# Attention scores from split float32r queries and keys, with pre-scaled query weights

A Trainium2 kernel in raw Bass, reviewed for correctness before it was run.

## The reference

~~~python
import numpy as np
import jax
import jax.numpy as jnp
def _softmax(x, axis=-1):
    return jax.nn.softmax(x, axis=axis)
def _gelu(x):
    return jax.nn.gelu(x, approximate=True)
def _silu(x):
    return jax.nn.silu(x)
def _sigmoid(x):
    return jax.nn.sigmoid(x)
def _layernorm(x, axis=-1, eps=1e-05):
    m = jnp.mean(x, axis=axis, keepdims=True)
    v = jnp.var(x, axis=axis, keepdims=True)
    return (x - m) / jnp.sqrt(v + eps)
def _scatter_add(tgt, idx, src, axis=0):
    return tgt.at[idx].add(src)
def _segment_sum(src, seg, n):
    return jax.ops.segment_sum(src, seg, n)
kernel_name = 'mk_macaron_d1_jaxref_r8_bf0d4b'
def setup_inputs(seed: int=0):
    np.random.seed(seed)
    _w = jnp.asarray
    def _L0_attn_setup():
        import jax, jax.numpy as jnp
        import numpy as np
        DIM = 128
        HEADS = 16
        HEAD_DIM = 64
        WINDOW = 64
        key = jax.random.key(seed)
        ks = jax.random.split(key, 9)
        s = lambda fan_in: 1.0 / np.sqrt(fan_in)
        x = jax.random.normal(ks[0], (2, 256, DIM), dtype=jnp.float32)
        W1 = jax.random.uniform(ks[1], (DIM, DIM), jnp.float32, -s(DIM), s(DIM))
        b1 = jax.random.uniform(ks[2], (DIM,), jnp.float32, -s(DIM), s(DIM))
        W2 = jax.random.uniform(ks[3], (DIM, DIM), jnp.float32, -s(DIM), s(DIM))
        b2 = jax.random.uniform(ks[4], (DIM,), jnp.float32, -s(DIM), s(DIM))
        Wg = jax.random.uniform(ks[5], (3 * HEADS * HEAD_DIM, DIM), jnp.float32, -s(DIM), s(DIM))
        bg = jax.random.uniform(ks[6], (3 * HEADS * HEAD_DIM,), jnp.float32, -s(DIM), s(DIM))
        Wo = jax.random.uniform(ks[7], (DIM, HEADS * HEAD_DIM), jnp.float32, -s(HEADS * HEAD_DIM), s(HEADS * HEAD_DIM))
        bo = jax.random.uniform(ks[8], (DIM,), jnp.float32, -s(HEADS * HEAD_DIM), s(HEADS * HEAD_DIM))
        return {'x': x, 'W1': W1, 'b1': b1, 'W2': W2, 'b2': b2, 'Wg': Wg, 'bg': bg, 'Wo': Wo, 'bo': bo}
    _L0_attn_in = _L0_attn_setup()
    def _L0_ffn_setup():
        import jax, jax.numpy as jnp
        import numpy as np
        DIM = 128
        HIDDEN = 384
        SCALE = 1.0 / 127.0
        def _dequant(w_int, dtype):
            return w_int.astype(dtype) * jnp.asarray(SCALE, dtype)
        key = jax.random.key(seed)
        k_x, k_g, k_u, k_d = jax.random.split(key, 4)
        x = jax.random.normal(k_x, (4, 256, DIM), dtype=jnp.float32)
        w_gate = jax.random.randint(k_g, (HIDDEN, DIM), -127, 128, dtype=jnp.int32)
        w_up = jax.random.randint(k_u, (HIDDEN, DIM), -127, 128, dtype=jnp.int32)
        w_down = jax.random.randint(k_d, (DIM, HIDDEN), -127, 128, dtype=jnp.int32)
        return {'x': x, 'w_gate': w_gate, 'w_up': w_up, 'w_down': w_down}
    _L0_ffn_in = _L0_ffn_setup()
    _d = {'L0_attn_x': _L0_attn_in['x'], 'L0_attn_W1': _L0_attn_in['W1'], 'L0_attn_b1': _L0_attn_in['b1'], 'L0_attn_W2': _L0_attn_in['W2'], 'L0_attn_b2': _L0_attn_in['b2'], 'L0_attn_Wg': _L0_attn_in['Wg'], 'L0_attn_bg': _L0_attn_in['bg'], 'L0_attn_Wo': _L0_attn_in['Wo'], 'L0_attn_bo': _L0_attn_in['bo'], 'L0_ffn_w_gate': _L0_ffn_in['w_gate'], 'L0_ffn_w_up': _L0_ffn_in['w_up'], 'L0_ffn_w_down': _L0_ffn_in['w_down']}
    _x0 = _d['L0_attn_x']
    _d['L0_attn_x'] = jax.random.normal(jax.random.fold_in(jax.random.key(seed), 1), (4, 1024, 128), dtype=_x0.dtype)
    del _x0
    return _d
def reference(L0_attn_x, L0_attn_W1, L0_attn_b1, L0_attn_W2, L0_attn_b2, L0_attn_Wg, L0_attn_bg, L0_attn_Wo, L0_attn_bo, L0_ffn_w_gate, L0_ffn_w_up, L0_ffn_w_down):
    def _L0_attn_ref(x, W1, b1, W2, b2, Wg, bg, Wo, bo):
        import jax, jax.numpy as jnp
        import numpy as np
        DIM = 128
        HEADS = 16
        HEAD_DIM = 64
        WINDOW = 64
        b, n, _ = x.shape
        h = jax.nn.silu(x @ W1.T + b1) @ W2.T + b2
        qkv = h @ Wg.T + bg
        q, k, v = jnp.split(qkv, 3, axis=-1)
        reshape = lambda t: t.reshape(b, n, HEADS, HEAD_DIM).transpose(0, 2, 1, 3)
        q, k, v = (reshape(q), reshape(k), reshape(v))
        dots = jnp.einsum('bhid,bhjd->bhij', q, k) * HEAD_DIM ** (-0.5)
        i = jnp.arange(n)[:, None]
        j = jnp.arange(n)[None, :]
        mask = j >= i + WINDOW
        dots = jnp.where(mask, -jnp.inf, dots)
        attn = jax.nn.softmax(dots, axis=-1)
        out = jnp.einsum('bhij,bhjd->bhid', attn, v)
        out = out.transpose(0, 2, 1, 3).reshape(b, n, HEADS * HEAD_DIM)
        return out @ Wo.T + bo
    def _L0_ffn_ref(x, w_gate, w_up, w_down):
        import jax, jax.numpy as jnp
        import numpy as np
        DIM = 128
        HIDDEN = 384
        SCALE = 1.0 / 127.0
        def _dequant(w_int, dtype):
            return w_int.astype(dtype) * jnp.asarray(SCALE, dtype)
        wg = _dequant(w_gate, x.dtype)
        wu = _dequant(w_up, x.dtype)
        wd = _dequant(w_down, x.dtype)
        gate = jnp.einsum('bsd,hd->bsh', x, wg)
        up = jnp.einsum('bsd,hd->bsh', x, wu)
        h = jax.nn.silu(gate) * up
        return jnp.einsum('bsh,dh->bsd', h, wd)
    x = L0_attn_x
    x = x + 0.5 * _L0_ffn_ref(_layernorm(x, axis=-1), L0_ffn_w_gate, L0_ffn_w_up, L0_ffn_w_down)
    x = x + _L0_attn_ref(_layernorm(x, axis=-1), L0_attn_W1, L0_attn_b1, L0_attn_W2, L0_attn_b2, L0_attn_Wg, L0_attn_bg, L0_attn_Wo, L0_attn_bo)
    x = x + 0.5 * _L0_ffn_ref(_layernorm(x, axis=-1), L0_ffn_w_gate, L0_ffn_w_up, L0_ffn_w_down)
    return x
_drawn_inputs = setup_inputs
def setup_inputs(seed=0):
    import zlib
    import numpy as np
    out = dict(_drawn_inputs(seed))
    spreads = {}
    factors = {'L0_attn_W1': 8.0,
     'L0_attn_b1': 8.0,
     'L0_attn_W2': 8.0,
     'L0_attn_b2': 8.0,
     'L0_attn_Wg': 8.0,
     'L0_attn_bg': 8.0,
     'L0_attn_Wo': 8.0,
     'L0_attn_bo': 8.0}
    for name, (base, spread) in spreads.items():
        noise = np.random.default_rng([zlib.crc32(name.encode()), seed]).standard_normal(out[name].shape)
        drawn = base * np.exp(spread * noise) if base else spread * noise
        out[name] = jnp.asarray(drawn.astype(out[name].dtype))
    for name, factor in factors.items():
        out[name] = (out[name] * factor).astype(out[name].dtype)
    return out
~~~

## The kernel before

This version passed the check below.

~~~python
from contextlib import ExitStack
import concourse.bass as bass
from concourse import mybir
F32 = mybir.dt.float32
F32R = mybir.dt.float32r
BF16 = mybir.dt.bfloat16
I32 = mybir.dt.int32
ALU = mybir.AluOpType
ACT = mybir.ActivationFunctionType
AX = mybir.AxisListType
P = 128
BANK = 512
MASKED = -3.0e38
EPS = 1e-5
class Tally:
    def __init__(self, sem, events, step=1):
        self.sem, self.events, self.step = sem, list(events), step
        self.per_pass = len(self.events) * step
    def after(self, event, turn):
        return (turn + 1) * self.per_pass + (self.events.index(event) + 1) * self.step
    def before(self, event, turn):
        return turn * self.per_pass + (self.events.index(event) + 1) * self.step
def macaron(nc, x, w1t, b1, w2t, b2, wqkvt, bqk, bv, wot, bo, wgatet, wupt, wdownt, out):
    TOK, D = x.shape
    BATCH, N = 4, TOK // 4
    DH, WINDOW = 64, 64
    PAIRS = wot.shape[0] // P
    TURNS = BATCH * PAIRS
    HID = wgatet.shape[1]
    HB = HID // P
    FS = 1.0 / 127.0
    CH = 512
    CHUNKS = TOK // CH
    CT = CH // P
    assert D == P and N == 1024 and CH == BANK
    STEPS = N // P
    width = [min(c * P + P + WINDOW, N) for c in range(STEPS)]
    blocks = [-(-w // P) for w in width]
    groups = [-(-2 * n // 4) for n in blocks]
    T_LAG, PV_LAG = 2, 3
    HEADS = "AB"
    SCORE = (0, 2)
    TRANSPOSED = (4, 5)
    ATTEND = 6
    MISC = 7
    JOBS = {0: ["k0"], 1: ["o2", "q0"], 2: ["k1"], 3: ["o3", "q1"], 4: ["v0"], 5: ["o0"], 6: ["v1"], 7: ["o1"]}
    JOB_ORDER = [(c, job) for c in range(STEPS) for job in JOBS[c]]
    T_BANK = {"ln1": 1, "ln2": 7}
    DOWN = 0
    WORK = 7
    def mask_pieces(c):
        lo, hi = c * P + WINDOW, width[c]
        cuts = [lo] + [b for b in (BANK,) if lo < b < hi] + [hi]
        return [(a // BANK, a % BANK, a - lo, b - a) for a, b in zip(cuts, cuts[1:])]
    with ExitStack() as ctx:
        def sb(name, shape, dt=F32):
            return ctx.enter_context(nc.sbuf_tensor(name, shape, dt))
        def sem(name):
            return ctx.enter_context(nc.semaphore(name))
        ident = sb("ident", [P, P])
        ident16 = sb("ident16", [P, P], BF16)
        mask16 = sb("mask16", [P, P], BF16)
        w1_sb = sb("w1_sb", [P, P])
        w2_sb = sb("w2_sb", [P, P])
        b1_sb = sb("b1_sb", [P, 1])
        b2_sb = sb("b2_sb", [P, 1])
        bqk_sb = sb("bqk_sb", [P, PAIRS, 2])
        bv_sb = sb("bv_sb", [P, PAIRS])
        bo_row = sb("bo_row", [1, P])
        ones_row = sb("ones_row", [1, P])
        bo_all = sb("bo_all", [P, P])
        wo_sb = sb("wo_sb", [P, PAIRS, P])
        wff = sb("wff", [P, 2 * HB, P], F32R)
        wdn = sb("wdn", [P, HB, P])
        xres = sb("xres", [P, TOK // P * D])
        h_sb = sb("h_sb", [P, TOK])
        probs = {(c, h): sb(f"probs{c}{h}", [P, blocks[c] * P]) for c in range(STEPS) for h in range(2)}
        probst = [sb(f"probst{k}", [P, 2 * STEPS, P]) for k in range(2)]
        negmax = sb("negmax", [P, STEPS, 2])
        sums = sb("sums", [P, STEPS, 2])
        recips = sb("recips", [P, STEPS, 2])
        qt = [sb(f"qt{r}", [P, N]) for r in range(2)]
        kt = [sb(f"kt{r}", [P, N]) for r in range(2)]
        vs = [sb(f"vs{r}", [P, STEPS, P]) for r in range(2)]
        attn = sb("attn", [P, STEPS, P])
        hslot = [sb(f"hslot{r}", [P, N]) for r in range(2)]
        wslot = [sb(f"wslot{r}", [P, 3, P]) for r in range(2)]
        bslot = [sb(f"bslot{r}", [P, 2]) for r in range(2)]
        LNS = ["ln1", "ln2"]
        xn = {ln: sb(f"xn_{ln}", [P, CT, D]) for ln in LNS}
        stats = {ln: sb(f"stats_{ln}", [P, CT, 6]) for ln in LNS}
        mv = {ln: sb(f"mv_{ln}", [P, CT, 2]) for ln in LNS}
        rstd = {ln: sb(f"rstd_{ln}", [P, CT]) for ln in LNS}
        veps = {ln: sb(f"veps_{ln}", [P, CT]) for ln in LNS}
        mhalf = sb("mhalf", [P, CT])
        xth = sb("xth", [P, 2, CH], F32R)
        gated = sb("gated", [P, HB, CH])
        hidden = sb("hidden", [P, HB, CH])
        x2t = sb("x2t", [P, CH])
        y1 = sb("y1", [P, CH])
        iload = sb("iload", [P, 3 * HID], I32)
        bvx = probst[0][:, 0:PAIRS, :]
        banks = ctx.enter_context(nc.psum_tensor("banks", [P, 8, BANK], F32))
        ints_loaded = sem("ints_loaded")
        x_loaded = sem("x_loaded")
        loaded = sem("loaded")
        consts = sem("consts")
        weights_ready = sem("weights_ready")
        gp_const = sem("gp_const")
        zeroed = sem("zeroed")
        bq_scaled = sem("bq_scaled")
        bvx_ready = sem("bvx_ready")
        bo_done = sem("bo_done")
        stored = sem("stored")
        idle = sem("idle")
        class Phase:
            pass
        def phase(name, lns):
            t = Phase()
            T = lambda n, ev, step=1: Tally(sem(f"{name}_{n}"), ev, step)
            t.stat = {ln: T(f"stat_{ln}", [f"{s}{k}" for s in "sa" for k in range(CT)]) for ln in lns}
            t.rstd = {ln: T(f"rstd_{ln}", ["e", "r"]) for ln in lns}
            t.norm = {ln: T(f"norm_{ln}", ["n"]) for ln in lns}
            t.tr = {ln: T(f"tr_{ln}", ["t"]) for ln in lns}
            t.copied = {ln: T(f"copied_{ln}", ["c"]) for ln in lns}
            t.xlo = T("xlo", ["l"])
            t.gu = T("gu", [f"g{j}" for j in range(HB)] + [f"u{j}" for j in range(HB)])
            t.silu = T("silu", [f"g{j}" for j in range(HB)])
            t.hid = T("hid", [f"h{j}" for j in range(HB)])
            t.down = T("down", ["d"])
            t.x1 = T("x1", ["x"])
            t.biased = T("biased", ["b"])
            t.m1 = T("m1", ["m"])
            t.y1 = T("y1", ["y"])
            t.m2 = T("m2", ["m"])
            t.h = T("h", ["h"])
            return t
        pa, pd = phase("a", LNS), phase("d", LNS[:1])
        T = lambda n, ev, step=1: Tally(sem(n), ev, step)
        by_head = [f"{c}{h}" for c in range(STEPS) for h in HEADS]
        scored = T("scored", by_head)
        maxed = T("maxed", by_head)
        exped = T("exped", by_head)
        inverted = T("inverted", range(STEPS))
        normed = T("normed", by_head)
        turned = T("turned", [(c, g) for c in range(STEPS) for g in range(groups[c])])
        taken = [T("taken_vector", [(c, g) for c in range(STEPS) for g in range(0, groups[c], 2)]),
                 T("taken_scalar", [(c, g) for c in range(STEPS) for g in range(1, groups[c], 2)])]
        attended = T("attended", range(STEPS))
        attn_out = T("attn_out", range(STEPS))
        proj = T("proj", ["k0", "q0", "k1", "q1", "v0", "v1"])
        qk_done = T("qk_done", ["k0", "q0", "k1", "q1"])
        v_done = T("v_done", ["v0", "v1"])
        wo_done = T("wo_done", ["o0", "o1", "o2", "o3"])
        wo_added = T("wo_added", ["o0", "o1", "o2", "o3"])
        slots = T("slots", ["h", "w", "b"], 16)
        credits = {
            "sync": [slots],
            "vector": [maxed, inverted, taken[0], v_done, wo_added],
            "scalar": [exped, taken[1], attn_out, qk_done],
            "tensor": [scored, turned, attended, proj, wo_done],
            "gpsimd": [normed],
        }
        for t in (pa, pd):
            credits["vector"] += [*t.stat.values(), *t.norm.values(), t.xlo, t.hid, t.x1]
            credits["gpsimd"] += [*t.rstd.values(), t.biased]
            credits["tensor"] += [*t.tr.values(), t.gu, t.down, t.m1, t.m2]
            credits["scalar"] += [*t.copied.values(), t.silu, t.y1, t.h]
        def give_credits(eng, name):
            for t in credits[name]:
                eng.sem_inc(t.sem, t.per_pass)
        def half(h):
            return slice(DH * h, DH * h + DH)
        def back(i, c, lag):
            return (i, c - lag) if c >= lag else (i - 1, c - lag + STEPS)
        def job_turn(job, c, i):
            return i + 1 if job[0] in "kqv" else i - 1 if job in ("o2", "o3") else i
        block = ctx.enter_context(nc.Block())
        @block.sync
        def _(sp):
            give_credits(sp, "sync")
            for dst, src in ((iload[:, 0:HID], wgatet), (iload[:, HID:2 * HID], wupt),
                             (iload[:, 2 * HID:3 * HID].rearrange("p (j n) -> p j n", j=HB), wdownt.rearrange("(j p) n -> p j n", p=P))):
                sp.dma_start(dst, src).then_inc(ints_loaded, 16)
            x_src = x.rearrange("(k p) d -> p k d", p=P)
            resident = xres[:].rearrange("p (k d) -> p k d", d=D)
            half_tiles = TOK // P // 2
            for k in range(2):
                tiles = slice(k * half_tiles, (k + 1) * half_tiles)
                sp.dma_start(resident[:, tiles, :], x_src[:, tiles, :]).then_inc(x_loaded, 16)
            for dst, src in (
                (w1_sb[:], w1t), (w2_sb[:], w2t), (b1_sb[:], b1), (b2_sb[:], b2),
                (bqk_sb[:], bqk.rearrange("p (g t) -> p g t", t=2)), (bv_sb[:], bv),
                (wo_sb[:], wot.rearrange("(g p) n -> p g n", p=P)), (bo_row[:], bo),
            ):
                sp.dma_start(dst, src).then_inc(loaded, 16)
            w_src = wqkvt.rearrange("p (t g n) -> p t g n", t=3, n=P)
            def load_slots(n, r):
                h_at = sp.snap((n // PAIRS) * N) if not isinstance(n, int) else 0
                g_at = sp.snap(n % PAIRS) if not isinstance(n, int) else n
                if not isinstance(n, int):
                    sp.wait_ge(proj.sem, proj.after("v1", n - 2))
                    sp.wait_ge(qk_done.sem, qk_done.after("q1", n - 2))
                if not (isinstance(n, int) and n == 0):
                    sp.wait_ge(slots.sem, slots.after("b", n - 1))
                sp.dma_start(hslot[r][:], h_sb[:, bass.ds(h_at, N)]).then_inc(slots.sem, 16)
                sp.dma_start(wslot[r][:].unsqueeze(2), w_src[:, :, bass.ds(g_at, 1), :]).then_inc(slots.sem, 16)
                sp.dma_start(bslot[r][:].unsqueeze(1), bqk_sb[:, bass.ds(g_at, 1), :]).then_inc(slots.sem, 16)
            sp.wait_ge(bq_scaled, 1)
            sp.wait_ge(pa.h.sem, pa.h.after("h", N // CH - 1))
            load_slots(0, 0)
            load_slots(1, 1)
            sp.wait_ge(pa.h.sem, pa.h.after("h", CHUNKS - 1))
            with sp.Fori(0, TURNS // 2 - 1) as i:
                load_slots(i * 2 + 2, 0)
                load_slots(i * 2 + 3, 1)
            out_dst = out.rearrange("(k p) d -> p k d", p=P)
            with sp.Fori(0, CHUNKS) as t:
                at = sp.snap(t * CT)
                sp.wait_ge(pd.x1.sem, pd.x1.after("x", t))
                sp.dma_start(out_dst[:, bass.ds(at, CT), :], resident[:, bass.ds(at, CT), :]).then_inc(stored, 16)
            sp.wait_ge(stored, 16 * CHUNKS)
        @block.gpsimd
        def _(pool):
            give_credits(pool, "gpsimd")
            nc.gpsimd.memset(ident[:], 0.0).then_inc(gp_const, 1)
            nc.gpsimd.memset(mask16[:], 0.0).then_inc(gp_const, 1)
            nc.gpsimd.memset(mhalf[:], -0.5).then_inc(gp_const, 1)
            pool.wait_ge(gp_const, 3)
            nc.gpsimd.affine_select(out=ident[:], in_=ident[:], compare_op=ALU.not_equal, fill=1.0, base=0,
                                    pattern=[[-1, P]], channel_multiplier=1).then_inc(gp_const, 1)
            nc.gpsimd.affine_select(out=mask16[:], in_=mask16[:], compare_op=ALU.is_ge, fill=MASKED, base=-1,
                                    pattern=[[-1, P]], channel_multiplier=1).then_inc(gp_const, 1)
            pool.wait_ge(gp_const, 5)
            nc.gpsimd.tensor_copy(ident16[:], ident[:]).then_inc(gp_const, 1)
            pool.wait_ge(gp_const, 6)
            def rstd_of(t, ln, turn):
                pool.wait_ge(t.stat[ln].sem, t.stat[ln].after(f"a{CT - 1}", turn))
                pool.sem_inc(idle, 1)
                nc.gpsimd.tensor_scalar(veps[ln][:], mv[ln][:, :, 1], EPS, None, ALU.add).then_inc(t.rstd[ln].sem, 1)
                pool.wait_ge(t.rstd[ln].sem, t.rstd[ln].after("e", turn))
                nc.gpsimd.tensor_tensor(rstd[ln][:], veps[ln][:], mhalf[:], ALU.pow).then_inc(t.rstd[ln].sem, 1)
            def add_bias(turn, at):
                pool.wait_ge(pa.norm["ln2"].sem, pa.norm["ln2"].after("n", turn))
                here = xres[:, bass.ds(at, CT * D)].rearrange("p (k d) -> p k d", d=D)
                nc.gpsimd.tensor_tensor(here, here, bo_all[:].unsqueeze(1).to_broadcast([P, CT, P]), ALU.add).then_inc(pa.biased.sem, 1)
            rstd_of(pa, "ln1", 0)
            rstd_of(pa, "ln1", 1)
            for c in range(STEPS):
                if width[c] < blocks[c] * P:
                    for h in range(2):
                        nc.gpsimd.memset(probs[c, h][:, width[c]:], 0.0).then_inc(zeroed, 1)
            pool.wait_ge(bo_done, 2)
            with pool.Fori(1, CHUNKS - 1) as t:
                at = pool.snap((t - 1) * CH)
                rstd_of(pa, "ln2", t - 1)
                rstd_of(pa, "ln1", t + 1)
                add_bias(t - 1, at)
            for t in range(CHUNKS - 2, CHUNKS):
                rstd_of(pa, "ln2", t)
                add_bias(t, t * CH)
            def normalise(c, i):
                pool.wait_ge(inverted.sem, inverted.after(c, i))
                pool.sem_inc(idle, 1)
                for h in range(2):
                    here = probs[c, h][:, 0:width[c]]
                    nc.gpsimd.tensor_scalar(here, here, recips[:, c, h:h + 1], None, ALU.mult).then_inc(normed.sem, 1)
            with pool.Fori(0, TURNS) as i:
                for c in range(STEPS):
                    normalise(c, i)
            rstd_of(pd, "ln1", 0)
            with pool.Fori(1, CHUNKS) as t:
                rstd_of(pd, "ln1", t)
        @block.scalar
        def _(act):
            give_credits(act, "scalar")
            def copy_transposed(t, ln, turn):
                act.wait_ge(t.tr[ln].sem, t.tr[ln].after("t", turn))
                if ln == "ln1":
                    act.wait_ge(t.gu.sem, t.gu.before(f"u{HB - 1}", turn))
                    nc.scalar.activation(xth[:, 0, :], banks[:, T_BANK[ln], :], ACT.Copy).then_inc(t.copied[ln].sem, 1)
                else:
                    act.wait_ge(t.m1.sem, t.m1.before("m", turn))
                    nc.scalar.activation(x2t[:], banks[:, T_BANK[ln], :], ACT.Copy).then_inc(t.copied[ln].sem, 1)
            def silus(t, turn):
                for j in range(HB):
                    act.wait_ge(t.gu.sem, t.gu.after(f"g{j}", turn))
                    act.wait_ge(t.hid.sem, t.hid.before(f"h{j}", turn))
                    nc.scalar.activation(gated[:, j, :], banks[:, 1 + j, :], ACT.Silu, scale=FS).then_inc(t.silu.sem, 1)
            def mlp(turn, at):
                act.wait_ge(pa.m1.sem, pa.m1.after("m", turn))
                nc.scalar.activation(y1[:], banks[:, T_BANK["ln2"], :], ACT.Silu, bias=b1_sb[:]).then_inc(pa.y1.sem, 1)
                act.wait_ge(pa.m2.sem, pa.m2.after("m", turn))
                nc.scalar.activation(h_sb[:, bass.ds(at, CH)], banks[:, T_BANK["ln2"], :], ACT.Identity, bias=b2_sb[:]).then_inc(pa.h.sem, 1)
            copy_transposed(pa, "ln1", 0)
            silus(pa, 0)
            copy_transposed(pa, "ln1", 1)
            act.wait_ge(bo_done, 1)
            nc.scalar.activation(bo_all[:], banks[:, WORK, 0:P], ACT.Copy).then_inc(bo_done, 1)
            with act.Fori(1, CHUNKS - 1) as t:
                at_last = act.snap((t - 1) * CH)
                silus(pa, t)
                copy_transposed(pa, "ln2", t - 1)
                copy_transposed(pa, "ln1", t + 1)
                mlp(t - 1, at_last)
            silus(pa, CHUNKS - 1)
            for t in range(CHUNKS - 2, CHUNKS):
                copy_transposed(pa, "ln2", t)
                mlp(t, t * CH)
            def queries_keys(name, n, r):
                kind, j = name[0], int(name[1])
                act.wait_ge(proj.sem, proj.after(name, n))
                dst = (qt if kind == "q" else kt)[r][:, j * BANK:(j + 1) * BANK]
                if kind == "q":
                    done = nc.scalar.activation(dst, banks[:, MISC, :], ACT.Identity, bias=bslot[r][:, 0:1], scale=DH ** -0.5)
                else:
                    done = nc.scalar.activation(dst, banks[:, MISC, :], ACT.Identity, bias=bslot[r][:, 1:2])
                done.then_inc(qk_done.sem, 1)
            def exps(c, i):
                act.wait_ge(turned.sem, turned.after((c, groups[c] - 1), i - 1))
                for h in range(2):
                    act.wait_ge(maxed.sem, maxed.after(f"{c}{HEADS[h]}", i))
                    src = banks[:, SCORE[h]:SCORE[h] + 2, :].rearrange("p b n -> p (b n)")[:, 0:width[c]]
                    nc.scalar.activation(probs[c, h][:, 0:width[c]], src, ACT.Exp, bias=negmax[:, c, h:h + 1],
                                         accum_out=sums[:, c, h:h + 1]).then_inc(exped.sem, 1)
            def take(c, g, i):
                act.wait_ge(turned.sem, turned.after((c, g), i))
                act.wait_ge(attended.sem, attended.after(*reversed(back(i, c, 2))))
                w = min(4, 2 * blocks[c] - 4 * g)
                nc.scalar.activation(probst[c % 2][:, 4 * g:4 * g + w, :].rearrange("p t q -> p (t q)"),
                                     banks[:, TRANSPOSED[g % 2], 0:w * P], ACT.Copy).then_inc(taken[1].sem, 1)
            def attention_out(c, i):
                act.wait_ge(attended.sem, attended.after(c, i))
                act.wait_ge(wo_done.sem, wo_done.after(f"o{c // 2}", i - 1))
                nc.scalar.activation(attn[:, c, :], banks[:, ATTEND, 0:P], ACT.Copy).then_inc(attn_out.sem, 1)
            def step(c, i, r, carry=True, here=True, more=True):
                ti, tc = back(i, c, T_LAG)
                ai, ac = back(i, c, PV_LAG)
                turning = c < STEPS + T_LAG and (carry or c >= T_LAG)
                if turning and groups[tc] > 1:
                    take(tc, 1, ti)
                if here:
                    exps(c, i)
                if carry or c >= PV_LAG:
                    attention_out(ac, ai)
                if turning and groups[tc] > 3:
                    take(tc, 3, ti)
                if more:
                    for job in JOBS[c]:
                        if job[0] in "kq":
                            queries_keys(job, i + 1, 1 - r)
            for name in qk_done.events:
                queries_keys(name, 0, 0)
            for c in range(STEPS):
                step(c, 0, 0, carry=False)
            with act.Fori(0, TURNS // 2 - 1) as i2:
                for c in range(STEPS):
                    step(c, i2 * 2 + 1, 1)
                for c in range(STEPS):
                    step(c, i2 * 2 + 2, 0)
            for c in range(STEPS):
                step(c, TURNS - 1, 1, more=False)
            for c in range(PV_LAG):
                tail_step = c
                ti, tc = back(TURNS, c, T_LAG)
                ai, ac = back(TURNS, c, PV_LAG)
                if c < T_LAG:
                    take(tc, 1, ti)
                attention_out(ac, ai)
                if c < T_LAG:
                    take(tc, 3, ti)
            copy_transposed(pd, "ln1", 0)
            with act.Fori(0, CHUNKS - 1) as t:
                silus(pd, t)
                copy_transposed(pd, "ln1", t + 1)
            silus(pd, CHUNKS - 1)
        @block.vector
        def _(dve):
            give_credits(dve, "vector")
            nc.vector.memset(ones_row[:], 1.0).then_inc(consts, 1)
            nc.vector.memset(bvx, 1.0).then_inc(consts, 1)
            dve.wait_ge(consts, 2)
            dve.wait_ge(ints_loaded, 16 * 3)
            nc.vector.tensor_copy(wff[:], iload[:, 0:2 * HID].rearrange("p (j n) -> p j n", n=P)).then_inc(weights_ready, 1)
            nc.vector.tensor_copy(wdn[:], iload[:, 2 * HID:3 * HID].rearrange("p (j n) -> p j n", n=P)).then_inc(weights_ready, 1)
            def statistics(t, ln, turn, at):
                dve.wait_ge(t.rstd[ln].sem, t.rstd[ln].before("r", turn))
                if ln == "ln2":
                    dve.wait_ge(t.x1.sem, t.x1.after("x", turn))
                for k in range(CT):
                    nc.vector.bn_stats(stats[ln][:, k, :], xres[:, bass.ds(at + k * D, D)]).then_inc(t.stat[ln].sem, 1)
                dve.wait_ge(t.stat[ln].sem, t.stat[ln].after(f"s{CT - 1}", turn))
                dve.sem_inc(idle, 1)
                for k in range(CT):
                    nc.vector.bn_aggr(mv[ln][:, k, :], stats[ln][:, k, :]).then_inc(t.stat[ln].sem, 1)
            def layernorm(t, ln, turn, at):
                dve.wait_ge(t.tr[ln].sem, t.tr[ln].before("t", turn))
                dve.wait_ge(t.rstd[ln].sem, t.rstd[ln].after("r", turn))
                for k in range(CT):
                    last = nc.vector.tensor_scalar(xn[ln][:, k, :], xres[:, bass.ds(at + k * D, D)], mv[ln][:, k, 0:1],
                                                   rstd[ln][:, k:k + 1], ALU.subtract, ALU.mult)
                last.then_inc(t.norm[ln].sem, 1)
            def low(t, turn):
                dve.wait_ge(t.copied["ln1"].sem, t.copied["ln1"].after("c", turn))
                nc.vector.tensor_tensor(xth[:, 1, :], banks[:, T_BANK["ln1"], :], xth[:, 0, :], ALU.subtract).then_inc(t.xlo.sem, 1)
            def gate(t, turn):
                for j in range(HB):
                    dve.wait_ge(t.silu.sem, t.silu.after(f"g{j}", turn))
                    dve.wait_ge(t.gu.sem, t.gu.after(f"u{j}", turn))
                    dve.wait_ge(t.down.sem, t.down.before("d", turn))
                    nc.vector.tensor_tensor(hidden[:, j, :], gated[:, j, :], banks[:, 1 + HB + j, :], ALU.mult).then_inc(t.hid.sem, 1)
            def residual(t, turn, at):
                dve.wait_ge(t.down.sem, t.down.after("d", turn))
                here = xres[:, bass.ds(at, CT * D)]
                nc.vector.scalar_tensor_tensor(out=here, in0=banks[:, DOWN, :], scalar=0.5 * FS * FS, in1=here,
                                               op0=ALU.mult, op1=ALU.add).then_inc(t.x1.sem, 1)
            dve.wait_ge(x_loaded, 16 * 2)
            statistics(pa, "ln1", 0, 0)
            layernorm(pa, "ln1", 0, 0)
            statistics(pa, "ln1", 1, CH)
            low(pa, 0)
            layernorm(pa, "ln1", 1, CH)
            dve.wait_ge(loaded, 16 * 8)
            for g in range(PAIRS):
                nc.vector.tensor_scalar(bvx[:, g, :], bvx[:, g, :], bv_sb[:, g:g + 1], None, ALU.mult).then_inc(bvx_ready, 1)
            nc.vector.tensor_scalar(bqk_sb[:, :, 0], bqk_sb[:, :, 0], DH ** -0.5, None, ALU.mult).then_inc(bq_scaled, 1)
            gate(pa, 0)
            low(pa, 1)
            residual(pa, 0, 0)
            with dve.Fori(1, CHUNKS - 1) as t:
                at_last, at, at_next = dve.snap((t - 1) * CH), dve.snap(t * CH), dve.snap((t + 1) * CH)
                statistics(pa, "ln2", t - 1, at_last)
                statistics(pa, "ln1", t + 1, at_next)
                layernorm(pa, "ln2", t - 1, at_last)
                layernorm(pa, "ln1", t + 1, at_next)
                gate(pa, t)
                low(pa, t + 1)
                residual(pa, t, at)
            t = CHUNKS - 1
            statistics(pa, "ln2", t - 1, (t - 1) * CH)
            layernorm(pa, "ln2", t - 1, (t - 1) * CH)
            gate(pa, t)
            residual(pa, t, t * CH)
            statistics(pa, "ln2", t, t * CH)
            layernorm(pa, "ln2", t, t * CH)
            dve.wait_ge(pa.biased.sem, pa.biased.after("b", CHUNKS - 1))
            def row_max(c, i):
                for h in range(2):
                    dve.wait_ge(scored.sem, scored.after(f"{c}{HEADS[h]}", i))
                    src = banks[:, SCORE[h]:SCORE[h] + 2, :].rearrange("p b n -> p (b n)")[:, 0:width[c]]
                    nc.vector.tensor_reduce(negmax[:, c, h:h + 1], src, AX.X, ALU.max, negate=True).then_inc(maxed.sem, 1)
            def invert(c, i):
                dve.wait_ge(exped.sem, exped.after(f"{c}B", i))
                nc.vector.reciprocal(recips[:, c, :], sums[:, c, :]).then_inc(inverted.sem, 1)
            def take(c, g, i):
                dve.wait_ge(turned.sem, turned.after((c, g), i))
                dve.wait_ge(attended.sem, attended.after(*reversed(back(i, c, 2))))
                w = min(4, 2 * blocks[c] - 4 * g)
                nc.vector.tensor_copy(probst[c % 2][:, 4 * g:4 * g + w, :].rearrange("p t q -> p (t q)"),
                                      banks[:, TRANSPOSED[g % 2], 0:w * P]).then_inc(taken[0].sem, 1)
            def values(name, n, r):
                j = int(name[1])
                dve.wait_ge(proj.sem, proj.after(name, n))
                nc.vector.tensor_copy(vs[r][:, 4 * j:4 * j + 4, :].rearrange("p m d -> p (m d)"), banks[:, MISC, :]).then_inc(v_done.sem, 1)
            def add_output(name, i):
                j = int(name[1])
                at = (i // PAIRS) * N + j * 2 * P
                at = at if isinstance(at, int) else dve.snap(at)
                dve.wait_ge(wo_done.sem, wo_done.after(name, i))
                dve.wait_ge(wo_added.sem, wo_added.after(name, i - 1))
                here = xres[:, bass.ds(at, 2 * P)]
                nc.vector.tensor_tensor(here, banks[:, MISC, 0:2 * P], here, ALU.add).then_inc(wo_added.sem, 1)
            def step(c, i, r, carry=True, more=True):
                ti, tc = back(i, c, T_LAG)
                turning = carry or c >= T_LAG
                row_max(c, i)
                if turning:
                    take(tc, 0, ti)
                for job in JOBS[c]:
                    if job[0] == "o" and (carry or job in ("o0", "o1")):
                        add_output(job, job_turn(job, c, i))
                if turning and groups[tc] > 2:
                    take(tc, 2, ti)
                invert(c, i)
                for job in JOBS[c]:
                    if job[0] == "v" and more:
                        values(job, i + 1, 1 - r)
            values("v0", 0, 0)
            values("v1", 0, 0)
            for c in range(STEPS):
                step(c, 0, 0, carry=False)
            with dve.Fori(0, TURNS // 2 - 1) as i2:
                for c in range(STEPS):
                    step(c, i2 * 2 + 1, 1)
                for c in range(STEPS):
                    step(c, i2 * 2 + 2, 0)
            for c in range(STEPS):
                step(c, TURNS - 1, 1, more=False)
            for c in range(T_LAG):
                ti, tc = back(TURNS, c, T_LAG)
                take(tc, 0, ti)
                take(tc, 2, ti)
            add_output("o2", TURNS - 1)
            add_output("o3", TURNS - 1)
            dve.wait_ge(wo_added.sem, wo_added.after("o3", TURNS - 1))
            statistics(pd, "ln1", 0, 0)
            layernorm(pd, "ln1", 0, 0)
            low(pd, 0)
            with dve.Fori(0, CHUNKS - 1) as t:
                at, at_next = dve.snap(t * CH), dve.snap((t + 1) * CH)
                statistics(pd, "ln1", t + 1, at_next)
                layernorm(pd, "ln1", t + 1, at_next)
                gate(pd, t)
                low(pd, t + 1)
                residual(pd, t, at)
            gate(pd, CHUNKS - 1)
            residual(pd, CHUNKS - 1, (CHUNKS - 1) * CH)
        @block.tensor
        def _(pe):
            give_credits(pe, "tensor")
            mm = nc.tensor.matmul
            def transposed(t, ln, turn):
                pe.wait_ge(t.norm[ln].sem, t.norm[ln].after("n", turn))
                for k in range(CT):
                    last = nc.tensor.transpose(banks[:, T_BANK[ln], k * P:(k + 1) * P], xn[ln][:, k, :], ident[:])
                last.then_inc(t.tr[ln].sem, 1)
            def gate_up(t, turn):
                pe.wait_ge(t.xlo.sem, t.xlo.after("l", turn))
                for j in range(2 * HB):
                    if j < HB:
                        pe.wait_ge(t.silu.sem, t.silu.before(f"g{j}", turn))
                    else:
                        pe.wait_ge(t.hid.sem, t.hid.before(f"h{j - HB}", turn))
                    mm(banks[:, 1 + j, :], wff[:, j, :], xth[:, 0, :], start=True, stop=False)
                    mm(banks[:, 1 + j, :], wff[:, j, :], xth[:, 1, :], start=False, stop=True).then_inc(t.gu.sem, 1)
            def down(t, turn):
                pe.wait_ge(t.hid.sem, t.hid.after(f"h{HB - 1}", turn))
                pe.wait_ge(t.x1.sem, t.x1.before("x", turn))
                for k in range(CT):
                    for j in range(HB):
                        last = mm(banks[:, DOWN, k * P:(k + 1) * P], hidden[:, j, k * P:(k + 1) * P], wdn[:, j, :],
                                  start=(j == 0), stop=(j == HB - 1))
                last.then_inc(t.down.sem, 1)
            def mlp1(turn):
                pe.wait_ge(pa.copied["ln2"].sem, pa.copied["ln2"].after("c", turn))
                mm(banks[:, T_BANK["ln2"], :], w1_sb[:], x2t[:], start=True, stop=True).then_inc(pa.m1.sem, 1)
            def mlp2(turn):
                pe.wait_ge(pa.y1.sem, pa.y1.after("y", turn))
                mm(banks[:, T_BANK["ln2"], :], w2_sb[:], y1[:], start=True, stop=True).then_inc(pa.m2.sem, 1)
            pe.wait_ge(gp_const, 6)
            transposed(pa, "ln1", 0)
            pe.wait_ge(weights_ready, 2)
            gate_up(pa, 0)
            pe.wait_ge(pa.silu.sem, pa.silu.after("g0", 0))
            transposed(pa, "ln1", 1)
            pe.wait_ge(loaded, 16 * 8)
            pe.wait_ge(consts, 2)
            pe.wait_ge(bvx_ready, PAIRS)
            for g in range(PAIRS):
                mm(banks[:, WORK, 0:P], bvx[:, g, :], wo_sb[:, g, :], start=(g == 0), stop=False)
            mm(banks[:, WORK, 0:P], ones_row[:], bo_row[:], start=False, stop=True).then_inc(bo_done, 1)
            down(pa, 0)
            pe.wait_ge(bo_done, 2)
            with pe.Fori(1, CHUNKS - 1) as t:
                gate_up(pa, t)
                pe.wait_ge(pa.h.sem, pa.h.before("h", t - 1))
                transposed(pa, "ln2", t - 1)
                mlp1(t - 1)
                pe.wait_ge(pa.silu.sem, pa.silu.after("g0", t))
                transposed(pa, "ln1", t + 1)
                down(pa, t)
                mlp2(t - 1)
            t = CHUNKS - 1
            gate_up(pa, t)
            pe.wait_ge(pa.h.sem, pa.h.before("h", t - 1))
            transposed(pa, "ln2", t - 1)
            mlp1(t - 1)
            down(pa, t)
            mlp2(t - 1)
            pe.wait_ge(pa.h.sem, pa.h.before("h", t))
            transposed(pa, "ln2", t)
            mlp1(t)
            mlp2(t)
            def misc_read(job, n):
                if job[0] in "kq":
                    pe.wait_ge(qk_done.sem, qk_done.after(job, n))
                elif job[0] == "v":
                    pe.wait_ge(v_done.sem, v_done.after(job, n))
                else:
                    pe.wait_ge(wo_added.sem, wo_added.after(job, n))
            def project(name, n, r):
                kind, j = name[0], int(name[1])
                if name == "k0":
                    pe.wait_ge(slots.sem, slots.after("b", n))
                w = wslot[r][:, "qkv".index(kind), :]
                bank = banks[:, MISC, :]
                if kind != "v":
                    last = mm(bank, w, hslot[r][:, j * BANK:(j + 1) * BANK], start=True, stop=True)
                else:
                    for m in range(4):
                        toks = slice((4 * j + m) * P, (4 * j + m + 1) * P)
                        last = mm(bank[:, m * P:(m + 1) * P], hslot[r][:, toks], w, start=True, stop=True)
                last.then_inc(proj.sem, 1)
            def output(name, i):
                j = int(name[1])
                g_at = (i % PAIRS) * P
                g_at = g_at if isinstance(g_at, int) else pe.snap(g_at)
                pe.wait_ge(attn_out.sem, attn_out.after(2 * j + 1, i))
                w = wo_sb[:].rearrange("p g n -> p (g n)")[:, bass.ds(g_at, P)]
                for b in range(2):
                    last = mm(banks[:, MISC, b * P:(b + 1) * P], attn[:, 2 * j + b, :], w, start=True, stop=True)
                last.then_inc(wo_done.sem, 1)
            def masks(c, i):
                pe.wait_ge(exped.sem, exped.after(*(lambda t, s: (f"{s}B", t))(*back(i, c, 1))))
                for h in range(2):
                    for b, col, m0, w in mask_pieces(c):
                        mm(banks[:, SCORE[h] + b, col:col + w], ident16[:], mask16[:, m0:m0 + w], start=True, stop=False, skip_group_check=True)
            def score(c, i, r):
                masked = {b for b, _, _, _ in mask_pieces(c)}
                if c == 0:
                    pe.wait_ge(qk_done.sem, qk_done.after("q1", i))
                edges = list(range(0, width[c], BANK)) + [width[c]]
                for b, (a, z) in enumerate(zip(edges, edges[1:])):
                    for h in range(2):
                        last = mm(banks[:, SCORE[h] + b, 0:z - a], qt[r][half(h), c * P:(c + 1) * P], kt[r][half(h), a:z],
                                  start=b not in masked, stop=True, skip_group_check=True)
                        if z == width[c]:
                            last.then_inc(scored.sem, 1)
            def turn(c, g, i):
                pe.wait_ge(normed.sem, normed.after(f"{c}B", i))
                if g >= 2:
                    pe.wait_ge(taken[g % 2].sem, taken[g % 2].after((c, g - 2), i))
                else:
                    n, s = back(i, c, 1)
                    if groups[s] <= g % 2:
                        n, s = back(i, c, 2)
                    k = max(k for k in range(groups[s]) if k % 2 == g % 2)
                    pe.wait_ge(taken[g % 2].sem, taken[g % 2].after((s, k), n))
                for t in range(4 * g, min(4 * g + 4, 2 * blocks[c])):
                    kb, h = t // 2, t % 2
                    last = nc.tensor.transpose(banks[:, TRANSPOSED[g % 2], (t - 4 * g) * P:(t - 4 * g + 1) * P],
                                               probs[c, h][:, kb * P:(kb + 1) * P], ident[:])
                last.then_inc(turned.sem, 1)
            def attend(c, i, r):
                if c == 0:
                    pe.wait_ge(v_done.sem, v_done.after("v1", i))
                n, s = back(i, c, 1)
                pe.wait_ge(attn_out.sem, attn_out.after(s, n))
                for e in range(2):
                    last = max((k for k in range(groups[c]) if k % 2 == e), default=None)
                    if last is not None:
                        pe.wait_ge(taken[e].sem, taken[e].after((c, last), i))
                for kb in range(blocks[c]):
                    for h in range(2):
                        last = mm(banks[half(h), ATTEND, 0:P], vs[r][:, kb, half(h)], probst[c % 2][:, 2 * kb + h, :],
                                  start=(kb == 0), stop=(kb == blocks[c] - 1), skip_group_check=True)
                last.then_inc(attended.sem, 1)
            def turns_of(c, i, gs):
                for g in gs:
                    if g < groups[c]:
                        turn(c, g, i)
            def step(c, i, r, carry=True, more=True, final=False):
                ti, tc = back(i, c, T_LAG)
                ai, ac = back(i, c, PV_LAG)
                turning, attending = carry or c >= T_LAG, carry or c >= PV_LAG
                def runs(job):
                    return more if job[0] in "kqv" else carry or job in ("o0", "o1")
                def do(job):
                    if not runs(job):
                        return
                    k = JOB_ORDER.index((c, job))
                    earlier = [(s, name, i) for s, name in JOB_ORDER[:k] if runs(name)]
                    s, name, t = earlier[-1] if earlier else (*JOB_ORDER[-1], i - 1)
                    misc_read(name, job_turn(name, s, t))
                    n = job_turn(job, c, i)
                    if job[0] in "kqv":
                        project(job, n, 1 - r)
                    else:
                        output(job, n)
                score(c, i, r)
                if turning:
                    turns_of(tc, ti, (0, 1))
                for job in JOBS[c]:
                    if job[0] == "o":
                        do(job)
                if attending:
                    attend(ac, ai, r if c >= PV_LAG else 1 - r)
                if turning:
                    turns_of(tc, ti, (2, 3))
                for job in JOBS[c]:
                    if job[0] != "o":
                        do(job)
                if not (final and c == STEPS - 1):
                    n, s = (i, c + 1) if c + 1 < STEPS else (i + 1, 0)
                    masks(s, n)
            pe.wait_ge(pa.h.sem, pa.h.after("h", CHUNKS - 1))
            pe.wait_ge(pa.x1.sem, pa.x1.after("x", CHUNKS - 1))
            pe.wait_ge(zeroed, 2 * sum(width[c] < blocks[c] * P for c in range(STEPS)))
            last = None
            for name in proj.events:
                if last:
                    misc_read(last, 0)
                project(name, 0, 0)
                last = name
            misc_read(last, 0)
            masks(0, 0)
            for c in range(STEPS):
                step(c, 0, 0, carry=False)
            with pe.Fori(0, TURNS // 2 - 1) as i2:
                for c in range(STEPS):
                    step(c, i2 * 2 + 1, 1)
                for c in range(STEPS):
                    step(c, i2 * 2 + 2, 0)
            for c in range(STEPS):
                step(c, TURNS - 1, 1, more=False, final=True)
            for c in range(PV_LAG):
                ti, tc = back(TURNS, c, T_LAG)
                ai, ac = back(TURNS, c, PV_LAG)
                if c < T_LAG:
                    turns_of(tc, ti, (0, 1))
                attend(ac, ai, 1)
                if c < T_LAG:
                    turns_of(tc, ti, (2, 3))
            misc_read("o1", TURNS - 1)
            output("o2", TURNS - 1)
            misc_read("o2", TURNS - 1)
            output("o3", TURNS - 1)
            pe.wait_ge(wo_added.sem, wo_added.after("o3", TURNS - 1))
            transposed(pd, "ln1", 0)
            with pe.Fori(0, CHUNKS - 1) as t:
                gate_up(pd, t)
                pe.wait_ge(pd.silu.sem, pd.silu.after("g0", t))
                transposed(pd, "ln1", t + 1)
                down(pd, t)
            gate_up(pd, CHUNKS - 1)
            down(pd, CHUNKS - 1)
def kernel(L0_attn_x, L0_attn_W1, L0_attn_b1, L0_attn_W2, L0_attn_b2, L0_attn_Wg, L0_attn_bg, L0_attn_Wo, L0_attn_bo,
           L0_ffn_w_gate, L0_ffn_w_up, L0_ffn_w_down):
    import numpy as np
    import concourse.bacc as bacc
    from concourse.bass_utils import run_bass_kernel_spmd
    x = np.asarray(L0_attn_x)
    bg = np.asarray(L0_attn_bg).reshape(3, -1, P)
    arrays = {
        "x": x.reshape(-1, x.shape[-1]),
        "w1t": np.asarray(L0_attn_W1).T, "b1": np.asarray(L0_attn_b1).reshape(-1, 1),
        "w2t": np.asarray(L0_attn_W2).T, "b2": np.asarray(L0_attn_b2).reshape(-1, 1),
        "wqkvt": np.asarray(L0_attn_Wg).T,
        "bqk": bg[0:2].transpose(2, 1, 0).reshape(P, -1), "bv": bg[2].T,
        "wot": np.asarray(L0_attn_Wo).T, "bo": np.asarray(L0_attn_bo).reshape(1, -1),
        "wgatet": np.asarray(L0_ffn_w_gate).T, "wupt": np.asarray(L0_ffn_w_up).T, "wdownt": np.asarray(L0_ffn_w_down).T,
    }
    nc = bacc.Bacc("TRN2", target_bir_lowering=False, num_devices=1)
    feed, args = {}, []
    for name, a in arrays.items():
        feed[f"in_{name}"] = np.ascontiguousarray(a)
        args.append(nc.dram_tensor(f"in_{name}", a.shape, mybir.dt.from_np(a.dtype), kind="ExternalInput").ap())
    out = nc.dram_tensor("y", arrays["x"].shape, F32, kind="ExternalOutput").ap()
    macaron(nc, *args, out)
    r = run_bass_kernel_spmd(nc, [feed], core_ids=[0])
    return r.results[0]["y"].reshape(x.shape)
~~~

## The change

The score matmuls leave plain float32 for float32r. Each query and key is kept as a rounded high part, written by ScalarE, and a residual low part, written by VectorE, and three products (high·high, high·low, low·high) accumulate in PSUM on top of the mask. The factor `DH ** -0.5` moves into a resident, pre-scaled copy of the query weights, so ScalarE and VectorE both form projection plus bias from the same bank. Precision should stay close to float32 while the score matmuls get cheaper.

~~~diff
--- before.py
+++ after.py
@@ -78,10 +78,11 @@
         probst = [sb(f"probst{k}", [P, 2 * STEPS, P]) for k in range(2)]
         negmax = sb("negmax", [P, STEPS, 2])
         sums = sb("sums", [P, STEPS, 2])
         recips = sb("recips", [P, STEPS, 2])
-        qt = [sb(f"qt{r}", [P, N]) for r in range(2)]
-        kt = [sb(f"kt{r}", [P, N]) for r in range(2)]
+        qt = [[sb(f"qt{r}{s}", [P, N], F32R) for s in range(2)] for r in range(2)]
+        kt = [[sb(f"kt{r}{s}", [P, N], F32R) for s in range(2)] for r in range(2)]
+        wq_sb = sb("wq_sb", [P, PAIRS * P])
         vs = [sb(f"vs{r}", [P, STEPS, P]) for r in range(2)]
         attn = sb("attn", [P, STEPS, P])
         hslot = [sb(f"hslot{r}", [P, N]) for r in range(2)]
         wslot = [sb(f"wslot{r}", [P, 3, P]) for r in range(2)]
@@ -148,17 +149,18 @@
                  T("taken_scalar", [(c, g) for c in range(STEPS) for g in range(1, groups[c], 2)])]
         attended = T("attended", range(STEPS))
         attn_out = T("attn_out", range(STEPS))
         proj = T("proj", ["k0", "q0", "k1", "q1", "v0", "v1"])
+        qk_high = T("qk_high", ["k0", "q0", "k1", "q1"])
         qk_done = T("qk_done", ["k0", "q0", "k1", "q1"])
         v_done = T("v_done", ["v0", "v1"])
         wo_done = T("wo_done", ["o0", "o1", "o2", "o3"])
         wo_added = T("wo_added", ["o0", "o1", "o2", "o3"])
-        slots = T("slots", ["h", "w", "b"], 16)
+        slots = T("slots", ["h", "w", "q", "b"], 16)
         credits = {
             "sync": [slots],
-            "vector": [maxed, inverted, taken[0], v_done, wo_added],
-            "scalar": [exped, taken[1], attn_out, qk_done],
+            "vector": [maxed, inverted, taken[0], v_done, wo_added, qk_done],
+            "scalar": [exped, taken[1], attn_out, qk_high],
             "tensor": [scored, turned, attended, proj, wo_done],
             "gpsimd": [normed],
         }
         for t in (pa, pd):
@@ -190,9 +192,9 @@
                 sp.dma_start(resident[:, tiles, :], x_src[:, tiles, :]).then_inc(x_loaded, 16)
             for dst, src in (
                 (w1_sb[:], w1t), (w2_sb[:], w2t), (b1_sb[:], b1), (b2_sb[:], b2),
                 (bqk_sb[:], bqk.rearrange("p (g t) -> p g t", t=2)), (bv_sb[:], bv),
-                (wo_sb[:], wot.rearrange("(g p) n -> p g n", p=P)), (bo_row[:], bo),
+                (wo_sb[:], wot.rearrange("(g p) n -> p g n", p=P)), (bo_row[:], bo), (wq_sb[:], wqkvt[:, 0:PAIRS * P]),
             ):
                 sp.dma_start(dst, src).then_inc(loaded, 16)
             w_src = wqkvt.rearrange("p (t g n) -> p t g n", t=3, n=P)
             def load_slots(n, r):
@@ -203,11 +205,12 @@
                     sp.wait_ge(qk_done.sem, qk_done.after("q1", n - 2))
                 if not (isinstance(n, int) and n == 0):
                     sp.wait_ge(slots.sem, slots.after("b", n - 1))
                 sp.dma_start(hslot[r][:], h_sb[:, bass.ds(h_at, N)]).then_inc(slots.sem, 16)
-                sp.dma_start(wslot[r][:].unsqueeze(2), w_src[:, :, bass.ds(g_at, 1), :]).then_inc(slots.sem, 16)
+                sp.dma_start(wslot[r][:, 1:3, :].unsqueeze(2), w_src[:, 1:3, bass.ds(g_at, 1), :]).then_inc(slots.sem, 16)
+                sp.dma_start(wslot[r][:, 0:1, :], wq_sb[:].rearrange("p (g n) -> p g n", n=P)[:, bass.ds(g_at, 1), :]).then_inc(slots.sem, 16)
                 sp.dma_start(bslot[r][:].unsqueeze(1), bqk_sb[:, bass.ds(g_at, 1), :]).then_inc(slots.sem, 16)
-            sp.wait_ge(bq_scaled, 1)
+            sp.wait_ge(bq_scaled, 2)
             sp.wait_ge(pa.h.sem, pa.h.after("h", N // CH - 1))
             load_slots(0, 0)
             load_slots(1, 1)
             sp.wait_ge(pa.h.sem, pa.h.after("h", CHUNKS - 1))
@@ -309,14 +312,10 @@
                 mlp(t, t * CH)
             def queries_keys(name, n, r):
                 kind, j = name[0], int(name[1])
                 act.wait_ge(proj.sem, proj.after(name, n))
-                dst = (qt if kind == "q" else kt)[r][:, j * BANK:(j + 1) * BANK]
-                if kind == "q":
-                    done = nc.scalar.activation(dst, banks[:, MISC, :], ACT.Identity, bias=bslot[r][:, 0:1], scale=DH ** -0.5)
-                else:
-                    done = nc.scalar.activation(dst, banks[:, MISC, :], ACT.Identity, bias=bslot[r][:, 1:2])
-                done.then_inc(qk_done.sem, 1)
+                nc.scalar.activation((qt if kind == "q" else kt)[r][0][:, j * BANK:(j + 1) * BANK], banks[:, MISC, :], ACT.Identity,
+                                     bias=bslot[r][:, 0:1] if kind == "q" else bslot[r][:, 1:2]).then_inc(qk_high.sem, 1)
             def exps(c, i):
                 act.wait_ge(turned.sem, turned.after((c, groups[c] - 1), i - 1))
                 for h in range(2):
                     act.wait_ge(maxed.sem, maxed.after(f"{c}{HEADS[h]}", i))
@@ -348,9 +347,9 @@
                 if more:
                     for job in JOBS[c]:
                         if job[0] in "kq":
                             queries_keys(job, i + 1, 1 - r)
-            for name in qk_done.events:
+            for name in qk_high.events:
                 queries_keys(name, 0, 0)
             for c in range(STEPS):
                 step(c, 0, 0, carry=False)
             with act.Fori(0, TURNS // 2 - 1) as i2:
@@ -419,12 +418,13 @@
             layernorm(pa, "ln1", 0, 0)
             statistics(pa, "ln1", 1, CH)
             low(pa, 0)
             layernorm(pa, "ln1", 1, CH)
-            dve.wait_ge(loaded, 16 * 8)
+            dve.wait_ge(loaded, 16 * 9)
             for g in range(PAIRS):
                 nc.vector.tensor_scalar(bvx[:, g, :], bvx[:, g, :], bv_sb[:, g:g + 1], None, ALU.mult).then_inc(bvx_ready, 1)
             nc.vector.tensor_scalar(bqk_sb[:, :, 0], bqk_sb[:, :, 0], DH ** -0.5, None, ALU.mult).then_inc(bq_scaled, 1)
+            nc.vector.tensor_scalar(wq_sb[:], wq_sb[:], DH ** -0.5, None, ALU.mult).then_inc(bq_scaled, 1)
             gate(pa, 0)
             low(pa, 1)
             residual(pa, 0, 0)
             with dve.Fori(1, CHUNKS - 1) as t:
@@ -457,8 +457,14 @@
                 dve.wait_ge(attended.sem, attended.after(*reversed(back(i, c, 2))))
                 w = min(4, 2 * blocks[c] - 4 * g)
                 nc.vector.tensor_copy(probst[c % 2][:, 4 * g:4 * g + w, :].rearrange("p t q -> p (t q)"),
                                       banks[:, TRANSPOSED[g % 2], 0:w * P]).then_inc(taken[0].sem, 1)
+            def queries_keys_low(name, n, r):
+                kind, j = name[0], int(name[1])
+                dve.wait_ge(qk_high.sem, qk_high.after(name, n))
+                high, low = (t[:, j * BANK:(j + 1) * BANK] for t in (qt if kind == "q" else kt)[r])
+                nc.vector.scalar_tensor_tensor(out=low, in0=banks[:, MISC, :], scalar=bslot[r][:, 0:1] if kind == "q" else bslot[r][:, 1:2],
+                                               in1=high, op0=ALU.add, op1=ALU.subtract).then_inc(qk_done.sem, 1)
             def values(name, n, r):
                 j = int(name[1])
                 dve.wait_ge(proj.sem, proj.after(name, n))
                 nc.vector.tensor_copy(vs[r][:, 4 * j:4 * j + 4, :].rearrange("p m d -> p (m d)"), banks[:, MISC, :]).then_inc(v_done.sem, 1)
@@ -484,8 +490,12 @@
                 invert(c, i)
                 for job in JOBS[c]:
                     if job[0] == "v" and more:
                         values(job, i + 1, 1 - r)
+                    if job[0] in "kq" and more:
+                        queries_keys_low(job, i + 1, 1 - r)
+            for name in qk_done.events:
+                queries_keys_low(name, 0, 0)
             values("v0", 0, 0)
             values("v1", 0, 0)
             for c in range(STEPS):
                 step(c, 0, 0, carry=False)
@@ -552,9 +562,9 @@
             pe.wait_ge(weights_ready, 2)
             gate_up(pa, 0)
             pe.wait_ge(pa.silu.sem, pa.silu.after("g0", 0))
             transposed(pa, "ln1", 1)
-            pe.wait_ge(loaded, 16 * 8)
+            pe.wait_ge(loaded, 16 * 9)
             pe.wait_ge(consts, 2)
             pe.wait_ge(bvx_ready, PAIRS)
             for g in range(PAIRS):
                 mm(banks[:, WORK, 0:P], bvx[:, g, :], wo_sb[:, g, :], start=(g == 0), stop=False)
@@ -620,13 +630,15 @@
                 if c == 0:
                     pe.wait_ge(qk_done.sem, qk_done.after("q1", i))
                 edges = list(range(0, width[c], BANK)) + [width[c]]
                 for b, (a, z) in enumerate(zip(edges, edges[1:])):
-                    for h in range(2):
-                        last = mm(banks[:, SCORE[h] + b, 0:z - a], qt[r][half(h), c * P:(c + 1) * P], kt[r][half(h), a:z],
-                                  start=b not in masked, stop=True, skip_group_check=True)
-                        if z == width[c]:
-                            last.then_inc(scored.sem, 1)
+                    terms = ((0, 0), (0, 1), (1, 0))
+                    for n, (sq, sk) in enumerate(terms):
+                        for h in range(2):
+                            last = mm(banks[:, SCORE[h] + b, 0:z - a], qt[r][sq][half(h), c * P:(c + 1) * P], kt[r][sk][half(h), a:z],
+                                      start=n == 0 and b not in masked, stop=n == 2, skip_group_check=True)
+                            if z == width[c] and n == 2:
+                                last.then_inc(scored.sem, 1)
             def turn(c, g, i):
                 pe.wait_ge(normed.sem, normed.after(f"{c}B", i))
                 if g >= 2:
                     pe.wait_ge(taken[g % 2].sem, taken[g % 2].after((c, g - 2), i))
~~~

## The check

The check is the build for the chip, then a run in the instruction-level simulator with its race detector on. The run must end, and the outputs must be finite and agree with the reference within bounds. The ways it can end:

A. it passes
B. a data race: two accesses to the same memory (SBUF, PSUM or DRAM) that nothing orders, a PSUM bank conflict among them
C. a semaphore race: a wait that different increments can meet, or an increment or clear that is not ordered with a wait and can change what the wait sees
D. deadlock or hang: instructions wait on each other for ever, whether the build finds the cycle, the simulator stops, or the run times out
E. NaN or inf turns up in an output or on the way
F. wrong values: finite, but they differ from the reference by more than the check allows
G. a read of memory that was never written or still holds another tile's data, or an access out of bounds
H. the build refuses the kernel: no space, an operand or instruction that the hardware rules do not allow, or a check of the builder such as low-precision accumulation
I. the chip stops the program with an error

## The review, before the run

**MISC bank.** PE writes it, ACT reads it for the high part, and now DVE reads it as well.
- ACT waits on `proj.after(name, n)`. DVE waits on `qk_high.after(name, n)`, so the two reads cannot overlap.
- PE's next write goes through `misc_read`, which waits on `qk_done`. DVE now increments that after its read, so both readers are finished. No bank conflict.

**qt/kt, two parities and two parts.**
- PE waits on `qk_done.after("q1", i)` at c == 0. DVE increments in the order k0, q0, k1, q1 (steps 0 to 3), matching the event list. Each increment follows ACT's `qk_high`, so both parts are visible.
- Reuse two turns later is ordered by `proj`. PE issues the projection for turn i+1 after every score of turn i-1, and DVE inherits this through ACT.
- ACT's overwrite of a high part that DVE read is ordered by `qk_done`, then PE, then `proj`.

**Deadlock.** The tightest new edge is PE's `o2` in step 1.
- It waits for `k0`'s low part, which DVE writes at the end of step 0, after `take(tc, 2)` and `invert(0)`.
- Those need ACT's `exps` and PE's step-0 turns. ACT's high part needs PE's step-0 projection and ACT's own step-0 work issued before it.
- All of this precedes PE's step 1. `k1` after `q0`, `o3` after `k1` and `v0` after `q1` have the same shape.
- In the prologue, PE runs k0, q0, k1, q1, v0, v1. ACT runs the first four, and DVE runs the four low parts and then the values, in matching order.
- In the last turn, `more=False` drops the jobs on all three engines.

**Counts.**
- `slots` has four events of 16, so 64 per pass. Four DMAs are issued per load, and `"b"` is still last. Each load waits for the whole previous one.
- `loaded` now gets nine DMAs, and both waits say `16 * 9`.
- `bq_scaled` gets two DVE increments and SP waits for 2, so no DMA reads `wq_sb` before it is scaled.
- Credits moved correctly: `qk_done` to vector, `qk_high` to scalar.

**Slots.**
- `wslot[r][:, 1:3, :]` and `[:, 0:1, :]` cover all three planes, and source and destination shapes match ([P,2,1,P] and [P,1,P]).
- `bslot` is now also read by DVE. SP's wait on `qk_done` q1 of n-2 covers DVE and ACT together.

**PSUM accumulation.**
- In a masked bank, the mask's `start=True` clears the bits over the bank. The first score term then overwrites unmasked columns and adds to masked ones, and terms two and three add everywhere.
- In an unmasked bank only n == 0 starts. For c = 3 both banks carry a mask piece.
- Head A stays in banks 0 and 1 and head B in 2 and 3, so the two 64-row tiles never share a bank. `scored` is incremented once per head, on term 2 of the last bank.

**Space.** Tensors come to about 195.7 kB per partition: probs 44 kB, q/k parts 32.8 kB, xres and h_sb 16.4 kB each. The Trainium skill's SBUF page gives about 208 KiB usable on trn2.

**Numerics.**
- The factor 0.125 is a power of two, so pre-scaling the weights is exact, and the bias was already scaled.
- `low` is `(psum + bias) - high`, matching ACT's sum. Only low·low and the rounding of `low` are lost, which is second order.
- Logits reach thousands because of the factor 8 on the weights, so an uncompensated float32r product would be risky. The three-term form is not. The mask at -3e38 plus scores does not overflow.

**Least trust.** The float32r matmul on 64-partition operands starting at partition 64 deserves the least. The earlier float32r use was K = 128 only. The skill's PSUM page says float32r forces the full column group; M is 128, so that fits, and every N (64 to 512) is even. A builder rule on row placement is the residual risk. The F32R output of `scalar_tensor_tensor` is also new, but `low()` already writes F32R through `tensor_tensor` with an F32R input.

Chances: A 0.83, B 0.03, C 0.01, D 0.02, E 0.01, F 0.04, G 0.01, H 0.04, I 0.01.

Forecast: A.

## The result

The version passed the check. It also gave the right result on a Trainium2 chip.

## Why

The kernel before passed. This version passed the simulator check with the race detector on and also gave the right result on a Trainium2 chip. No run with a part left out is shown, so every slip below is reasoned from the code and was not run.

**Two engines read one MISC bank.** PE writes the projection. ACT reads it after `act.wait_ge(proj.sem, proj.after(name, n))`, and DVE reads it after `dve.wait_ge(qk_high.sem, qk_high.after(name, n))`. PE's next write passes `misc_read`, which waits on `qk_done`, and DVE now raises that last. The chain is PE, ACT, DVE, PE. Had DVE waited on `proj` as `values` does, it and ACT could have read the same bank together, and the high part might not yet have been written.

**Both engines form the same number.** The low part is `(psum + bias) - high`, so it is a true residual only if ACT wrote the rounding of that same sum. The old ACT line had `scale=DH ** -0.5`, and the low-part instruction's two operations are the bias add and the subtract. The change drops the scale and puts it in `wq_sb`. The factor is 1/8, a power of two, so this costs no precision. Had the scale stayed on ACT alone, the low part would have held seven eighths of the unscaled projection.

**Scaled weights before their use.** DVE increments `bq_scaled` once for the bias and once for the weights, and SP waits for 2 before the first `load_slots`. A wait left at 1 would not by itself have ordered SP's copy of `wq_sb` after the rewrite. SP's next wait, on `pa.h` of turn 1, would still have done so, because that value depends on a DVE layernorm issued after the scaling.

**Slot counts.** Each load issues four DMAs and `slots` lists `["h", "w", "q", "b"]`, so one pass is 64. The credit is 64, and the wait for load 0 is 64 + 64 = 128, which is met only when all four have landed. With three events listed, the credit would have been 48 and the wait 96, which any three of the four DMAs could meet.

**Three terms in one PSUM bank.** `start=n == 0 and b not in masked` lets only the first term open an unmasked bank. In a masked bank the mask matmul opens it, and no score term does. As the Trainium skill's PSUM page puts it, a first-in-group matmul clears the written bits of the whole bank in the quadrants it writes, and later ones add where the bit is set and overwrite where it is clear. So term one overwrites the unmasked columns, adds onto the mask, and sets the bits; the other two add. Had `start=b not in masked` stayed on all three terms, only the last product would have survived in an unmasked bank.

**Completion of a score.** `scored` is raised only when `z == width[c] and n == 2`, once per head. Raising it on every term would have tripled the count and let `row_max` read a bank that PE was still writing.

**Order without a cycle.** DVE's low parts run in steps 0 to 3 in the order of the `qk_done` events. PE's `o2` in step 1 waits for `k0`'s low part from DVE's step 0. That part needs PE's work of step 0 or earlier.

**Numerics.** The feed-forward layer already splits its moving operand into high and low. Its weights are whole numbers up to 127, so two products suffice there. Here both operands are real-valued, and the two cross terms cover the rounding of each.

The evidence does not settle how much error remains, whether two terms would have passed, or whether the change is faster.

## On a chip

A simulator pass leaves open how the hardware rounds float32r, and how it treats float32r operands that start at partition 64. The chip run shows that neither spoiled the result for this version and these inputs, to within its comparison; no page or code shown gives the width of float32r, so the point rests on nothing shown beyond that run.

## The review in hindsight

The forecast was right. The deciding steps were the MISC bank chain ("DVE waits on `qk_high.after(name, n)`, so the two reads cannot overlap"), the slot count of 64 per pass, and the reading of `start` in masked and unmasked banks. Each was closed by a line of code.

The numerics step was thinner. "Logits reach thousands because of the factor 8 on the weights" was stated without working it out, and "second order" was given without a figure for float32r's rounding. The conclusion held, but the review could not have told a wide margin from a narrow one.

The place given the least trust, float32r operands starting at partition 64, turned out sound in the build, in the simulator and on the chip.

## What to carry to other kernels

When a value is split into a high and a low part by two engines, check that both form the same sum, with scale and bias alike, and that the bank is freed only after the second reader. When one matmul becomes several terms, check that only the first matmul of the group in that bank starts it, with any mask written earlier counted as the first. Check too that the completion count is raised on the last term alone. When a load gains a DMA, recount every wait on its semaphore.
